# Macaron layer: LoRA-expert half feed-forwards around windowed grouped-query attention

A Trainium2 kernel in raw Bass, and a series of changes to it. Each change is traced through the code, then its result is given.

The kernel runs a half-step feed-forward part with LoRA experts, a windowed attention part and a second feed-forward part over 1024 tokens held in `x`. Matmul operands are split into a high and a low float32r part, and each product is taken in three passes. Attention goes through 8 groups of two halves with 8 slots each, which makes 128 units. In one slot PE projects for the next half, computes `scores` for the next unit into `S[s % 2]` and transposes the previous unit's `prob`, while ACT takes exponentials and high parts, VectorE takes minima, normalisation and low parts, and GpSimd works on rope products and low parts. All order between engines comes from counting semaphores such as `s_done`, `min_done`, `exp_done`, `norm_done`, `t_done` and `a_free`.

## The inputs

The reference program's inputs, by name, type and shape:

~~~text
L0_attn_x: float32 [4, 256, 512]
L0_attn_wq: float32 [512, 4096]
L0_attn_wk: float32 [512, 1024]
L0_attn_wv: float32 [512, 1024]
L0_attn_wo: float32 [4096, 512]
L0_ffn_W_base: float32 [512, 512]
L0_ffn_b_base: float32 [512]
L0_ffn_W_router: float32 [8, 512]
L0_ffn_lora_A: float32 [8, 16, 512]
L0_ffn_lora_B: float32 [8, 512, 16]
~~~

## The kernel

This version passes the check below. Parts that the changes do not touch are left out, as marked.

~~~python
from contextlib import ExitStack
import numpy as np
import concourse.bass as bass
import concourse.mybir as mybir
from concourse.alu_op_type import AluOpType as ALU
F32 = mybir.dt.float32
F32R = mybir.dt.float32r
I32 = mybir.dt.int32
ACT = mybir.ActivationFunctionType
P = 128
BATCH, SEQ, HID = 4, 256, 512
TOK = BATCH * SEQ
NT = TOK // P
KT = HID // P
HEADS, KV, DH = 32, 8, 128
G = HEADS // KV
WINDOW = 128
EXPERTS, RANK, OUT = 8, 16, 512
ER = EXPERTS * RANK
ARW = ER + EXPERTS
EPS = 1e-5
SCALE = DH ** -0.5
THETA = 10000.0
HALF = 512
HT = HALF // P
FAR = 3.0e38
FMAX = 3.4e38
RSQRT_MAGIC = 1597463007.0
NEWTON = 3
WARM = 7
RING = 5
SLOTS = 8
CHUNKS = (9,) * SLOTS
FIRST = [sum(CHUNKS[:s]) for s in range(SLOTS + 1)]
ENDS = {s: m for m in range(6) for s in range(SLOTS) if FIRST[s] < 12 * (m + 1) <= FIRST[s + 1]}
PASSES = ((0, 0), (0, 1), (1, 0))
assert WINDOW == P and SEQ == 2 * P and OUT == HID and G * DH == HID
def constants():
    ident = np.eye(P, dtype=np.float32)
    i, j = np.arange(P)[:, None], np.arange(P)[None, :]
    causal, past = j <= i, j > i
    mask = np.where(np.concatenate([causal, past, causal], axis=1), 0.0, FAR).astype(np.float32)
    side = np.stack([~causal.T, causal.T], axis=1).astype(np.float32)
    half = DH // 2
    inv = np.power(np.float32(THETA), -np.arange(half, dtype=np.float32) / np.float32(half)).astype(np.float32)
    ang = (inv[:, None] * np.arange(SEQ, dtype=np.float32)[None, :]).astype(np.float32)
    cos, sin = np.cos(ang).astype(np.float32), np.sin(ang).astype(np.float32)
    cos = np.concatenate([cos, cos], axis=0)
    sin = np.concatenate([-sin, sin], axis=0)
    neg = np.float32(-SCALE)
    rope = np.stack([cos, sin, neg * cos, neg * sin], axis=1).astype(np.float32)
    return ident, mask, np.ascontiguousarray(side), np.ascontiguousarray(rope)
def macaron(nc, x_in, wq, wk, wv, wo, w_base, b_base, w_router, lora_a, lora_b, ident_in, mask_in, side_in, rope_in, out):
    ctx = ExitStack()
    with ctx:
        def sb(name, shape, dt=F32):
            return ctx.enter_context(nc.sbuf_tensor(name, shape, dt))
        def sem(name):
            return ctx.enter_context(nc.semaphore(name))
# ... lines 60 to 109 left out
        wb_keep = [nc.dram_tensor(f"wb_keep_{s}", [P, KT, OUT], F32, kind="Internal").ap() for s in ("hi", "lo")]
        bank = [ctx.enter_context(nc.psum_tensor(f"bank{i}", [P, 512], F32)) for i in range(8)]
        A, S, T, O, C = bank[0:2], bank[2:4], bank[4], bank[5:7], bank[7]
        OUTB = [[[bank[4], bank[5]], [bank[6], bank[7]]], [[bank[0], bank[1]], [bank[6], bank[7]]]]
        def ht_bank(f, pr):
            if f == 0:
                return bank[2] if pr == NT // 2 - 1 else bank[0]
            return bank[4] if pr else bank[3]
        def xt_bank(ln, t):
            if ln == 1 and 4 <= t < 6:
                return S[t % 2]
            if ln == 1 and t >= 6 or ln == 2 and t >= 2:
                return bank[4 + t % 2]
            return A[t % 2]
        def xn_buf(ln, t):
            if ln == 1:
                return (prob, sm)[t % 2][:, :, P:3 * P]
            return swap[:, t % 2, :].rearrange("p (a n) -> p a n", a=2)
# ... lines 128 to 156 left out
        def wait(eng, s, n):
            if not isinstance(n, int) or n > 0:
                eng.wait_ge(s, n)
        def v_half(t, i):
            return t.rearrange("p (b i n) -> p b i n", b=2, i=2)[:, :, i, :]
        def wk_pos(g):
            return 10 * g
        def wq_pos(g, i):
            return 10 * g + 1 + i
        def wv_pos(g):
            return 10 * g + 5
        def wo_pos(g, i):
            return 10 * g + 6 + i
        def wk_lo(g):
            return 10 * g + 1
        def wq_lo(g, i):
            return 10 * g + 2 + i
        def wv_lo(g):
            return 10 * g + 6
        def wo_lo(g, i):
            return 10 * g + 7 + i
# ... lines 178 to 192 left out
        def _(sp):
# ... lines 194 to 201 left out
            for c in range(OUT // P):
                sp.dma_start(lbv[:, c, :, :], lora_b[:, c * P:(c + 1) * P, :].rearrange("e p r -> p e r")).then_inc(lbr_landed, 16)
            sp.dma_start(mask[:, :], mask_in).then_inc(tables_landed, 16)
            sp.dma_start(rope[:, :, :], rope_in).then_inc(tables_landed, 16)
            def piece(slot, src):
                sp.dma_start(raw[:, slot, :] if len(src.shape) == 2 else
                             raw[:, slot, :].rearrange("p (t n) -> p t n", t=KT), src).then_inc(raw_landed[slot], 16)
            def wk_src(w, g):
                return w[:, bass.ds(g * DH, DH)].rearrange("(t p) n -> p t n", p=P)
            def wq_src(g, i):
                return wq[i * P:(i + 1) * P, bass.ds(g * (G * DH), G * DH)]
            def group(g, last):
                order = [("o", i) for i in range(G)]
                if not last:
                    order += [("k", 0)] + [("q", i) for i in range(KT)] + [("v", 0)]
                for kind, i in order:
                    if kind == "k":
                        sp.wait_ge(conv_lo, wv_lo(g))
                        off, src = 4, wk_src(wk, g + 1)
                    elif kind == "o":
                        sp.wait_ge(conv_lo, wq_lo(g, i))
                        off, src = i, wo[bass.ds(g * (G * DH) + i * DH, DH), :]
                    elif kind == "q":
                        sp.wait_ge(conv_lo, wo_lo(g, i))
                        off, src = 5 + i, wq_src(g + 1, i)
                    else:
                        sp.wait_ge(conv_lo, wk_lo(g + 1))
                        off, src = 9, wk_src(wv, g + 1)
                    piece((6 + off) % RING, src)
# ... lines 231 to 243 left out
            sp.wait_ge(kept, 32)
            sp.wait_ge(s_done, SLOTS * (2 * KV - 1))
            for s in range(2):
                sp.dma_start(wb[s].bitcast(F32), wb_keep[s]).then_inc(refetched, 16)
# ... lines 248 to 253 left out
        def _(pool):
# ... lines 255 to 258 left out
            def bias(f, t):
                if f == 0 and t == 0:
                    pool.wait_ge(prep_hi, 8)
                pool.wait_ge(xn_done, NT * 2 * f + t + 1)
                nc.gpsimd.tensor_tensor(x[:, t, :], x[:, t, :], half_bias[:, :], ALU.add).then_inc(biased, 1)
            steps = [0]
            def then(ins):
                steps[0] += 1
                ins.then_inc(pool_step, 1)
                pool.wait_ge(pool_step, steps[0])
            def norm_rstd(ln, t0, t1):
                pool.wait_ge(aggr, NT * ln + t1)
                then(nc.gpsimd.tensor_scalar(shift[:, t0:t1], mv[:, t0:t1, 0], -1.0, None, ALU.mult))
                rstd_steps(nc.gpsimd, then, t0, t1)
                nc.gpsimd.tensor_tensor(shift[:, t0:t1], shift[:, t0:t1], rstd[:, t0:t1], ALU.mult).then_inc(rstd_done, 1)
            def split_lo(n, slot, hi, lo):
                pool.wait_ge(conv_hi, n + 1)
                src = raw[:, slot, :]
                if len(hi.shape) == 3:
                    src = src.rearrange("p (t n) -> p t n", t=KT)
                nc.gpsimd.tensor_tensor(lo, src, hi.bitcast(F32), ALU.subtract).then_inc(conv_lo, 1)
            def rope_sin(j, m):
                r = 5 * j + m
                w = swap[:, m % 2, :].rearrange("p (b s) -> p b s", b=2)
                tab = rope[:, 1 if m == 0 else 3, :].unsqueeze(1).broadcast_to([P, 2, SEQ])
                pool.wait_ge(swap_done, r + 1)
                nc.gpsimd.tensor_tensor(w, w, tab, ALU.mult).then_inc(t2_done, 1)
            def p_part(u, s):
                pool.wait_ge(ptlo_done, u + 1)
                pool.sem_inc(mask_turn, 1)
                h = s % G
                nc.gpsimd.affine_select(pT_both[:, :, 2, h, :], pT_both[:, :, 1, h, :].bitcast(F32),
                                        pattern=[[0, 2], [1, P]], compare_op=ALU.is_ge, fill=zero,
                                        base=0, channel_multiplier=-1).then_inc(parted, 1)
            def rope_lo(j, m, par):
                r = 5 * j + m
                hi = k[0][:, par, :] if m == 0 else q[0][:, par, m - 1, :]
                lo = k[1][:, par, :] if m == 0 else q[1][:, par, m - 1, :]
                pool.wait_ge(qhi_done, r + 1)
                nc.gpsimd.tensor_tensor(lo, rot[:, m % 2, :], hi.bitcast(F32), ALU.subtract).then_inc(qlo_done, 1)
            def weights(g, hf, s, last):
                if hf == 0 and s == 4:
                    for i in range(G):
                        split_lo(wo_pos(g, i), (6 + i) % RING, wo_s[0][:, i, :], wo_s[1][:, i, :])
                if hf == 0 and s == 5 and not last:
                    split_lo(wk_pos(g + 1), (6 + 4) % RING, wk_s[0][:, :, :], wk_s[1][:, :, :])
                if (hf, s) in ((0, 7), (1, 0)) and not last:
                    for i in ((0, 1) if hf == 0 else (2, 3)):
                        split_lo(wq_pos(g + 1, i), (6 + 5 + i) % RING, wq_s[0][:, i, :], wq_s[1][:, i, :])
                if hf == 1 and s == 2 and not last:
                    split_lo(wv_pos(g + 1), (6 + 9) % RING, wv_s[0][:, :, :], wv_s[1][:, :, :])
            def group(g, first, last):
                for hf in range(2):
                    for s in range(SLOTS):
                        split, m = (ENDS.get(c) if not (last and hf == 1) else None for c in (s - 1, s))
                        if m is not None and m < 5:
                            rope_sin(2 * g + hf + 1, m)
                        if last and hf == 1 and s in (1, 5):
                            norm_rstd(2, s // 2, s // 2 + 2)
                        if not (first and hf == 0 and s == 0):
                            p_part(16 * g + 8 * hf + s - 1, s - 1)
                        if split is not None and split < 5:
                            rope_lo(2 * g + hf + 1, split, 1 - hf)
                        weights(g, hf, s, last)
            norm_rstd(0, 2, 4)
            bias(0, 0)
            bias(0, 1)
            norm_rstd(0, 4, NT)
            bias(0, 2)
            bias(0, 3)
            split_lo(0, 0, wk_s[0][:, :, :], wk_s[1][:, :, :])
            norm_rstd(1, 0, 2)
# ... lines 331 to 353 left out
        def _(act):
# ... lines 355 to 358 left out
            def prepare_router():
                act.wait_ge(prep_tr, 1)
                nc.scalar.activation(ar[0][:, :, 0:ER], bank[2][:, :].rearrange("p (t n) -> p t n", t=KT),
                                     ACT.Copy).then_inc(prep_hi, 1)
                act.wait_ge(prep_tr, 2)
                nc.scalar.activation(ar[0][:, :, ER:ARW], bank[3][:, 0:KT * EXPERTS].rearrange("p (t n) -> p t n", t=KT),
                                     ACT.Copy).then_inc(prep_hi, 1)
            def prepare_dense(lo, hi):
                for d in range(lo, hi):
                    act.wait_ge(prep_tr, 3 + d)
                    nc.scalar.activation(wb[0][:, d, :], bank[4 + d][:, :], ACT.Copy).then_inc(prep_hi, 1)
            def prepare_lora_b():
                act.wait_ge(prep_tr, 7)
                nc.scalar.activation(lb[0][:, :], bank[6][:, :], ACT.Copy).then_inc(prep_hi, 1)
                act.wait_ge(prep_tr, 8)
                nc.scalar.activation(half_bias[:, :], bank[7][:, :], ACT.Copy, scale=0.5).then_inc(prep_hi, 1)
            def x_hi(ln, t):
                i = NT * ln + t
                act.wait_ge(tr_done, i + 1)
                nc.scalar.activation(xnT[0][:, :, t * P:(t + 1) * P],
                                     xt_bank(ln, t)[:, :].rearrange("p (c n) -> p c n", c=KT), ACT.Copy).then_inc(xhi_done, 1)
            def xn(ln, t):
                i = NT * ln + t
                wait(act, tr_done, i - 1)
                nc.scalar.activation(xn_buf(ln, t), x[:, t, :].rearrange("p (a n) -> p a n", a=2), ACT.Identity,
                                     bias=shift[:, t:t + 1], scale=rstd[:, t:t + 1]).then_inc(xn_done, 1)
            def ht_hi(f, pr):
                p = 4 * f + pr
                act.wait_ge(ht_done, p + 1)
                wait(act, out_done, NT * f + 2 * (pr - 1))
                nc.scalar.activation(oT[0][:, pr % 2, 0, 0:2, :], ht_bank(f, pr)[:, 0:2 * P].rearrange("p (i n) -> p i n", i=2),
                                     ACT.Copy).then_inc(hthi_done, 1)
            def router_copy(f, pr):
                p = 4 * f + pr
                act.wait_ge(ar_done, p + 1)
                for i in range(2):
                    last = nc.scalar.activation(ar_part[:, i, :], S[i][:, ARW:2 * ARW], ACT.Copy)
                last.then_inc(ar_copied, 1)
            def router_exp(f, pr):
                p = 4 * f + pr
                act.wait_ge(esub_done, p + 1)
                if p == 0:
                    act.wait_ge(preset, 3)
                nc.scalar.activation(ebuf[:, pr % 2, :, 0:EXPERTS], esub[:, :, :], ACT.Exp).then_inc(e_done, 1)
            def split_hi(n, slot, count, dst):
                act.wait_ge(raw_landed[slot], 16 * count)
                src = raw[:, slot, :]
                if len(dst.shape) == 3:
                    src = src.rearrange("p (t n) -> p t n", t=KT)
                nc.scalar.activation(dst, src, ACT.Copy).then_inc(conv_hi, 1)
            def weights(g, hf, s, last, part):
                def count(off):
                    return 2 * g + (6 + off) // RING + 1
                if hf == 0 and s == 4:
                    for i in part:
                        wait(act, c_done, 8 * g)
                        split_hi(wo_pos(g, i), (6 + i) % RING, count(i), wo_s[0][:, i, :])
                if hf == 0 and s == 5 and part[0] and not last:
                    act.wait_ge(a_done, 6 * (2 * g + 1) + 1)
                    split_hi(wk_pos(g + 1), (6 + 4) % RING, count(4), wk_s[0][:, :, :])
                if hf == 0 and s == 7 and not last:
                    for i in part:
                        act.wait_ge(a_done, 6 * (2 * g + 1) + 5)
                        split_hi(wq_pos(g + 1, i), (11 + i) % RING, count(5 + i), wq_s[0][:, i, :])
                if hf == 1 and s == 2 and part[0] and not last:
                    act.wait_ge(a_done, 6 * (2 * g + 1) + 6)
                    split_hi(wv_pos(g + 1), 15 % RING, count(9), wv_s[0][:, :, :])
            def rope_swap(j, m):
                r = 5 * j + m
                act.wait_ge(a_done, 6 * j + m + 1)
                wait(act, sum_done, {0: r, 1: r - 2}.get(m, r - 1))
                half = DH // 2
                for a, b in ((0, half), (half, 0)):
                    last = nc.scalar.activation(swap[a:a + half, m % 2, :], A[m % 2][b:b + half, :], ACT.Copy)
                    last.then_inc(swap_done, 1) if a else None
            def rope_hi(j, m, par):
                r = 5 * j + m
                hi = k[0][:, par, :] if m == 0 else q[0][:, par, m - 1, :]
                act.wait_ge(sum_done, r + 1)
                wait(act, s_done, SLOTS * (j - 1))
                nc.scalar.activation(hi, rot[:, m % 2, :], ACT.Copy).then_inc(qhi_done, 1)
            def v_copy(j):
                act.wait_ge(a_done, 6 * j + 6)
                act.wait_ge(sum_done, 5 * j + 4)
                nc.scalar.activation(v_half(swap[:, 1, :], 0), v_half(A[1][:, :], 0), ACT.Copy).then_inc(vcopy_done, 1)
            def v_hi(j, par):
                act.wait_ge(vt_done, j + 1)
                wait(act, pv_done, 4 * (j - 1))
                nc.scalar.activation(v[0][:, par, :, :], A[1][:, :].rearrange("p (t n) -> p t n", t=HT),
                                     ACT.Copy).then_inc(vhi_done, 1)
            def softmax_exp(u, s):
                act.wait_ge(min_done, u + 1)
                for i, (lo, hi) in enumerate(((0, P), (P, 2 * P))):
                    src = S[s % 2][:, 2 * P:3 * P] if i else sm[:, s % 2, 0:P]
                    last = nc.scalar.activation(S[s % 2][:, lo:hi], src, ACT.Exp,
                                                bias=nmax[:, s % 2, i:i + 1], scale=-1.0,
                                                accum_out=rsum[:, s % 2, i:i + 1])
                last.then_inc(exp_done, 1)
            def p_hi(u, s, beta):
                act.wait_ge(t_done, u + 1)
                wait(act, pv_done, 2 * beta)
                nc.scalar.activation(pT[0][:, 0:2, s % G, :], T[:, 0:2 * P].rearrange("p (c n) -> p c n", c=2),
                                     ACT.Copy).then_inc(pthi_done, 1)
            def o_hi(beta, par):
                for i in range(2):
                    act.wait_ge(pv_done, 2 * beta + i + 1)
                    wait(act, c_done, 2 * (beta - 1))
                    nc.scalar.activation(oT[0][:, par, i, :, :], O[i][:, :].rearrange("p (h n) -> p h n", h=G),
                                         ACT.Copy).then_inc(othi_done, 1)
            def group(g, first, last):
                for hf in range(2):
                    for s in range(SLOTS):
                        u, beta, b = 16 * g + 8 * hf + s, 4 * g + 2 * hf + s // G, s // G
                        start = first and hf == 0
                        softmax_exp(u, s)
                        if s == 0:
                            v_hi(2 * g + hf, hf)
                        weights(g, hf, s, last, (0, 1))
                        split, m = (ENDS.get(c) if not (last and hf == 1) else None for c in (s - 1, s))
                        if m == 5:
                            v_copy(2 * g + hf + 1)
                        elif m is not None:
                            rope_swap(2 * g + hf + 1, m)
                        if not (start and s == 0):
                            p_hi(u - 1, s - 1, beta - (s % G == 0))
                        if last and hf == 1 and s == 2:
                            act.wait_ge(sum_done, 5 * 2 * KV)
                            act.wait_ge(vt_done, 2 * KV)
                            act.wait_ge(rstd_done, 6)
                            xn(2, 0)
                            xn(2, 1)
                        if last and hf == 1 and s == 3:
                            x_hi(2, 0)
                            x_hi(2, 1)
                        if last and hf == 1 and s == 7:
                            act.wait_ge(rstd_done, 7)
                            xn(2, 2)
                            xn(2, 3)
                        if s % G == 1 and not (start and b == 0):
                            o_hi(beta - 1, (b + 1) % 2)
                        if split is not None and split < 5:
                            rope_hi(2 * g + hf + 1, split, 1 - hf)
                        weights(g, hf, s, last, (2, 3))
            act.wait_ge(warm_ready, 1)
            nc.scalar.activation(rsum[:, 0, 0:1], sm[:, 0, 0:1], ACT.Exp)
            prepare_router()
            prepare_dense(0, KT // 2)
            x_hi(0, 0)
            x_hi(0, 1)
            prepare_dense(KT // 2, KT)
            router_copy(0, 0)
# ... lines 510 to 595 left out
        def _(dve):
            steps = [0]
            def then(ins):
                steps[0] += 1
                ins.then_inc(step, 1)
                dve.wait_ge(step, steps[0])
# ... lines 602 to 610 left out
            def norm_rstd(ln, t0, t1):
                dve.wait_ge(aggr, NT * ln + t1)
                rstd_steps(nc.vector, then, t0, t1)
                if ln:
                    nc.vector.scalar_tensor_tensor(shift[:, t0:t1], mv[:, t0:t1, 0], -1.0, rstd[:, t0:t1],
                                                   ALU.mult, ALU.mult).then_inc(shift_done, 1)
            def norm(ln, t0, t1):
                for t in range(t0, t1):
                    norm_stats(ln, t)
                norm_rstd(ln, t0, t1)
            def xn(ln, t):
                nc.vector.tensor_scalar(xn_buf(ln, t), x[:, t, :].rearrange("p (a n) -> p a n", a=2), mv[:, t, 0:1], rstd[:, t:t + 1],
                                        ALU.subtract, ALU.mult).then_inc(xn_done, 1)
            def x_lo(ln, t):
                i = NT * ln + t
                dve.wait_ge(xhi_done, i + 1)
                c = slice(t * P, (t + 1) * P)
                nc.vector.tensor_tensor(xnT[1][:, :, c], xt_bank(ln, t)[:, :].rearrange("p (c n) -> p c n", c=KT),
                                        xnT[0][:, :, c].bitcast(F32), ALU.subtract).then_inc(xlo_done, 1)
            def router(f, pr):
# ... lines 631 to 639 left out
                nc.vector.tensor_tensor(esub[:, :, :], logits[:, :, :], top[:, :, 0:1].broadcast_to([P, 2, EXPERTS]),
                                        ALU.subtract).then_inc(esub_done, 1)
                wait(dve, ht_done, p)
                for i in range(2):
                    nc.vector.tensor_tensor(sm[:, i, 0:ER], S[i][:, 0:ER], ar_part[:, i, 0:ER], ALU.add)
# ... lines 645 to 665 left out
            def ht_lo(f, pr):
                p = 4 * f + pr
                dve.wait_ge(hthi_done, p + 1)
                nc.vector.tensor_tensor(oT[1][:, pr % 2, 0, 0:2, :], ht_bank(f, pr)[:, 0:2 * P].rearrange("p (i n) -> p i n", i=2),
                                        oT[0][:, pr % 2, 0, 0:2, :].bitcast(F32), ALU.subtract).then_inc(htlo_done, 1)
            def ffn_out(f, pr):
                for i in range(2):
                    t = 2 * pr + i
                    dve.wait_ge(out_done, NT * f + t + 1)
                    dve.wait_ge(biased, NT * f + t + 1)
                    nc.vector.scalar_tensor_tensor(x[:, t, :], OUTB[f][pr % 2][i][:, :], 0.5, x[:, t, :],
                                                   ALU.mult, ALU.add).then_inc(x_out, 1)
            def prepare_router():
                dve.wait_ge(prep_hi, 1)
                nc.vector.tensor_tensor(ar[1][:, :, 0:ER], bank[2][:, :].rearrange("p (t n) -> p t n", t=KT),
                                        ar[0][:, :, 0:ER].bitcast(F32), ALU.subtract).then_inc(prep_lo, 1)
                dve.wait_ge(prep_hi, 2)
                nc.vector.tensor_tensor(ar[1][:, :, ER:ARW], bank[3][:, 0:KT * EXPERTS].rearrange("p (t n) -> p t n", t=KT),
                                        ar[0][:, :, ER:ARW].bitcast(F32), ALU.subtract).then_inc(prep_lo, 1)
            def prepare_dense():
                for d in range(KT):
                    dve.wait_ge(prep_hi, 3 + d)
                    nc.vector.tensor_tensor(wb[1][:, d, :], bank[4 + d][:, :], wb[0][:, d, :].bitcast(F32),
                                            ALU.subtract).then_inc(prep_lo, 1)
            def prepare_lora_b():
                dve.wait_ge(prep_hi, 7)
                nc.vector.tensor_tensor(lb[1][:, :], bank[6][:, :], lb[0][:, :].bitcast(F32),
                                        ALU.subtract).then_inc(prep_lo, 1)
            def rope_cos(j, m):
                r = 5 * j + m
                dve.wait_ge(swap_done, r + 1)
                wait(dve, qlo_done, {0: r, 1: r - 2}.get(m, r - 1))
                nc.vector.tensor_tensor(rot[:, m % 2, :].rearrange("p (b s) -> p b s", b=2),
                                        A[m % 2][:, :].rearrange("p (b s) -> p b s", b=2),
                                        rope[:, 0 if m == 0 else 2, :].unsqueeze(1).broadcast_to([P, 2, SEQ]),
                                        ALU.mult).then_inc(a_free, 1)
            def rope_sum(j, m):
                r = 5 * j + m
                dve.wait_ge(t2_done, r + 1)
                dve.wait_ge(a_free, 6 * j + m + 1)
                nc.vector.tensor_tensor(rot[:, m % 2, :], rot[:, m % 2, :], swap[:, m % 2, :],
                                        ALU.add).then_inc(sum_done, 1)
            def v_diff(j):
                dve.wait_ge(vcopy_done, j + 1)
                nc.vector.tensor_tensor(v_half(swap[:, 1, :], 1), v_half(A[1][:, :], 1), v_half(swap[:, 1, :], 0),
                                        ALU.subtract).then_inc(vdiff_done, 1)
            def v_lo(j, par):
                dve.wait_ge(vhi_done, j + 1)
                nc.vector.tensor_tensor(v[1][:, par, :, :], A[1][:, :].rearrange("p (t n) -> p t n", t=HT),
                                        v[0][:, par, :, :].bitcast(F32), ALU.subtract).then_inc(a_free, 1)
            def softmax_min(u, s):
                dve.wait_ge(s_done, u + 1)
                wait(dve, exp_done, u - 1)
                sc = S[s % 2]
                nc.vector.tensor_tensor(sm[:, s % 2, 0:P], sc[:, P:2 * P], mask[:, 0:P], ALU.add).then_inc(part_done, 1)
                nc.vector.copy_predicated(sc[:, 2 * P:3 * P], mask[:, P:2 * P].bitcast(I32), sc[:, 3 * P:4 * P]).then_inc(part_done, 1)
                dve.wait_ge(part_done, 2 * u + 2)
                nc.vector.memset(gate[:, :], 0.0)
                nc.vector.tensor_tensor_reduce(sm[:, s % 2, 0:P], sc[:, 0:P], sm[:, s % 2, 0:P], 1.0, FMAX,
                                               ALU.add, ALU.min, nmax[:, s % 2, 0:1])
                nc.vector.tensor_reduce(nmax[:, s % 2, 1:2], sc[:, 2 * P:3 * P],
                                        axis=mybir.AxisListType.X, op=ALU.min).then_inc(min_done, 1)
            def softmax_norm(u, s):
                dve.wait_ge(exp_done, u + 1)
                nc.vector.reciprocal(rinv[:, s % 2, :], rsum[:, s % 2, :]).then_inc(rinv_done, 1)
                dve.wait_ge(rinv_done, u + 1)
                wait(dve, t_done, u - 1)
                nc.vector.tensor_tensor(prob[:, s % 2, 0:2 * P].rearrange("p (c n) -> p c n", c=2),
                                        S[s % 2][:, 0:2 * P].rearrange("p (c n) -> p c n", c=2),
                                        rinv[:, s % 2, :].unsqueeze(2).broadcast_to([P, 2, P]),
                                        ALU.mult).then_inc(norm_done, 1)
            def p_lo(u, s):
                dve.wait_ge(pthi_done, u + 1)
                nc.vector.tensor_tensor(pT[1][:, 0:2, s % G, :], T[:, 0:2 * P].rearrange("p (c n) -> p c n", c=2),
                                        pT[0][:, 0:2, s % G, :].bitcast(F32), ALU.subtract).then_inc(ptlo_done, 1)
            def o_lo(beta, par):
                for i in range(2):
                    dve.wait_ge(othi_done, 2 * beta + i + 1)
                    nc.vector.tensor_tensor(oT[1][:, par, i, :, :], O[i][:, :].rearrange("p (h n) -> p h n", h=G),
                                            oT[0][:, par, i, :, :].bitcast(F32), ALU.subtract).then_inc(otlo_done, 1)
            def x_add(beta, b, i):
                dve.wait_ge(c_done, 2 * beta + i + 1)
                wait(dve, x_added, 2 * beta + i)
                nc.vector.tensor_tensor(x[:, 2 * b + i, :], C[:, :], x[:, 2 * b + i, :], ALU.add).then_inc(x_added, 1)
            def ffn_start(s):
                if s in (0, 4):
                    norm_stats(2, s // 2)
                    norm_stats(2, s // 2 + 1)
                if s == 3:
                    x_lo(2, 0)
                    x_lo(2, 1)
            def group(g, first, last):
                for hf in range(2):
                    for s in range(SLOTS):
                        u, beta, b = 16 * g + 8 * hf + s, 4 * g + 2 * hf + s // G, 2 * hf + s // G
                        start = first and b == 0
                        split, m = (ENDS.get(c) if not (last and hf == 1) else None for c in (s - 1, s))
                        if s == 0 and not (last and hf == 1):
                            v_lo(2 * g + hf, hf)
                        if s % G == 3 and not start:
                            x_add(beta - 1, (b - 1) % BATCH, 0)
                        if s % G == 0 and not (first and b < 2):
                            x_add(beta - 2, (b - 2) % BATCH, 1)
                        softmax_norm(u, s)
                        if split is not None and split < 5:
                            rope_sum(2 * g + hf + 1, split)
                        if m is not None and m < 5:
                            rope_cos(2 * g + hf + 1, m)
                        if not (start and s == 0):
                            p_lo(u - 1, s - 1)
                        if m == 5:
                            v_diff(2 * g + hf + 1)
                        if s == 0 and last and hf == 1:
                            v_lo(2 * g + hf, hf)
                        if not (last and hf == 1 and s == SLOTS - 1):
                            softmax_min(u + 1, (s + 1) % SLOTS)
                        if s % G == 1 and not start:
                            o_lo(beta - 1, (b + 1) % 2)
                        if last and hf == 1:
                            ffn_start(s)
            nc.vector.memset(sm[:, 0, :], 0.0).then_inc(warm_ready, 1)
            norm(0, 0, 2)
            xn(0, 0)
# ... lines 789 to 868 left out
        def _(pe):
# ... lines 870 to 897 left out
            def x_transpose(ln, t):
                i = NT * ln + t
                pe.wait_ge(xn_done, i + 1)
                wait(pe, xlo_done, i - 1)
                for c in range(KT):
                    last = tp(xt_bank(ln, t)[:, c * P:(c + 1) * P], xn_buf(ln, t)[:, c // 2, c % 2 * P:(c % 2 + 1) * P], ident[:, :])
                last.then_inc(tr_done, 1)
            def lora_router(f, pr):
                for i in range(2):
                    c = slice((2 * pr + i) * P, (2 * pr + i + 1) * P)
                    pe.wait_ge(xhi_done, NT * 2 * f + 2 * pr + i + 1)
                    if f == 1 and pr == 0:
                        pe.wait_ge(norm_done, 16 * KV - 1 + i)
                    for d in range(KT):
                        mm(S[i][:, 0:2 * ARW], xnT[0][:, d, c], ar_both[:, d, :, :], start=(d == 0), stop=False)
                for i in range(2):
                    c = slice((2 * pr + i) * P, (2 * pr + i + 1) * P)
                    pe.wait_ge(xlo_done, NT * 2 * f + 2 * pr + i + 1)
                    for d in range(KT):
                        last = mm(S[i][:, 0:ARW], xnT[1][:, d, c], ar[0][:, d, :], start=False, stop=(d == KT - 1))
                last.then_inc(ar_done, 1)
            def dense(f, pr, lo=0, hi=24):
                for step_ in range(lo, hi):
                    i, n, d = step_ // 12, step_ % 12 // KT, step_ % KT
                    if step_ == 0 and pr >= 2:
                        pe.wait_ge(x_out, NT * f + 2 * pr - 2)
                    a, b = PASSES[n]
                    mm(OUTB[f][pr % 2][i][:, :], xnT[a][:, d, (2 * pr + i) * P:(2 * pr + i + 1) * P], wb[b][:, d, :],
                       start=(n == 0 and d == 0), stop=False)
            def h_transpose(f, pr):
                p = 4 * f + pr
                pe.wait_ge(hw_done, p + 1)
                if ht_bank(f, pr) in (bank[0], bank[4]):
                    pe.wait_ge(xlo_done, NT * 2 * f + min(2 * pr + 3, NT))
                for i in range(2):
                    last = tp(ht_bank(f, pr)[:, i * P:(i + 1) * P], sm[:, i, 0:ER], ident[:, :])
                last.then_inc(ht_done, 1)
            def lora_out(f, pr):
                pe.wait_ge(htlo_done, 4 * f + pr + 1)
                for i in range(2):
                    for n, (a, b) in enumerate(PASSES):
                        last = mm(OUTB[f][pr % 2][i][:, :], oT[a][:, pr % 2, 0, i, :], lb[b][:, :],
                                  start=False, stop=(n == 2))
                    last.then_inc(out_done, 1)
            def project(j, hf, lo, hi, g):
                for n in range(lo, hi):
                    m, i = n // 12, n % 12
                    if i == 0:
                        wait(pe, a_free, 6 * j + m - 1)
                    if hf == 0 and i == 0 and m in (0, 1, 5):
                        pe.wait_ge(conv_hi, {0: wk_pos(g), 1: wq_pos(g, KT - 1), 5: wv_pos(g)}[m] + 1)
                    if hf == 0 and i == 2 * KT and m in (0, 1, 5):
                        pe.wait_ge(conv_lo, {0: wk_lo(g), 1: wq_lo(g, KT - 1), 5: wv_lo(g)}[m])
                    a, b = PASSES[i // KT]
                    d = i % KT
                    w = wk_s[a][:, d, :] if m == 0 else wv_s[a][:, d, :] if m == 5 else wq_s[a][:, d, (m - 1) * DH:m * DH]
                    last = mm(A[m % 2][:, :], w, xnT[b][:, d, hf * HALF:(hf + 1) * HALF],
                              start=(i == 0), stop=(i == 11))
                    if i == 11:
                        last.then_inc(a_done, 1)
            def v_transpose(j):
                pe.wait_ge(vdiff_done, j + 1)
                for t in range(HT):
                    last = tp(A[1][:, t * DH:(t + 1) * DH], swap[:, 1, t * P:(t + 1) * P], ident[:, :])
                last.then_inc(vt_done, 1)
            def scores(u, s, j, hf):
                b, h = s // G, s % G
                pe.wait_ge(qlo_done, 5 * j + 2 + h)
                wait(pe, norm_done, u - 1)
                q0, q1 = (slice(b * SEQ + i * P, b * SEQ + (i + 1) * P) for i in range(2))
                mm(S[s % 2][:, 0:2 * P], q[0][:, hf, h, q0], k_both[:, :, hf, q0], start=True, stop=False)
                mm(S[s % 2][:, 0:P], q[1][:, hf, h, q0], k[0][:, hf, q0], start=False, stop=True)
                for n, (a, c) in enumerate(PASSES):
                    last = mm(S[s % 2][:, 2 * P:4 * P], q[a][:, hf, h, q1], k[c][:, hf, b * SEQ:(b + 1) * SEQ],
                              start=(n == 0), stop=(n == 2))
                last.then_inc(s_done, 1)
            def p_transpose(u, s):
                pe.wait_ge(norm_done, u + 1)
                wait(pe, ptlo_done, u)
                for c in range(2):
                    last = tp(T[:, c * P:(c + 1) * P], prob[:, s % 2, c * P:(c + 1) * P], ident[:, :])
                last.then_inc(t_done, 1)
            def values(beta, par, b, j):
                pe.wait_ge(a_free, 6 * j + 6)
                pe.wait_ge(ptlo_done, 4 * beta + 4)
                wait(pe, otlo_done, 2 * beta)
                for i, blocks in enumerate((((0, 0),), ((1, 0), (2, 1)))):
                    todo = [(blk, kb, a, c) for blk, kb in blocks for a, c in PASSES]
# ... lines 986 to 991 left out
            def out_project(beta, par, i, g):
                pe.wait_ge(conv_hi, wo_pos(g, G - 1) + 1)
                pe.wait_ge(othi_done, 2 * beta + i + 1)
                wait(pe, x_added, 2 * beta + i)
                for n, (a, c) in enumerate(((0, 0), (0, 1), (1, 0))):
                    if c:
# ... lines 998 to 1001 left out
                        last = mm(C[:, :], oT[a][:, par, i, h, :], wo_s[c][:, h, :],
                                  start=(h == 0 and n == 0), stop=(h == G - 1 and n == 2))
                last.then_inc(c_done, 1)
            def group(g, first, last):
                for hf in range(2):
                    j = 2 * g + hf
                    for s in range(SLOTS):
                        u, beta, b = 16 * g + 8 * hf + s, 4 * g + 2 * hf + s // G, 2 * hf + s // G
                        start = first and b == 0
                        if s == 0 and not start:
                            v_transpose(j)
                        if start and s == 0:
                            pe.wait_ge(xlo_done, 2 * NT)
                        if not (last and hf == 1):
                            project(j + 1, 1 - hf, FIRST[s], FIRST[s + 1], g + hf)
                        elif s >= 4:
                            if s == 4:
                                pe.wait_ge(refetched, 32)
                                pe.wait_ge(xlo_done, 2 * NT + 2)
                            dense(1, 0, 6 * (s - 4), 6 * (s - 3))
                        if s == 0 and start:
                            v_transpose(j)
                        prev_hf = ((b - 1) % BATCH) // 2
                        if s < SLOTS - 1:
                            scores(u + 1, s + 1, j, hf)
                        elif not (last and hf == 1):
                            scores(u + 1, 0, j + 1, 1 - hf)
                        if not (start and s == 0):
                            p_transpose(u - 1, s - 1)
                        if last and hf == 1 and s == 3:
                            x_transpose(2, 0)
                            x_transpose(2, 1)
                        if s % G == 1 and not start:
                            values(beta - 1, prev_hf, (b - 1) % 2, j - (s < G))
                        if s % G >= 2 and not start:
                            out_project(beta - 1, (b - 1) % 2, s % G - 2, g if b else g - 1)
            prepare()
            x_transpose(0, 0)
            x_transpose(0, 1)
            pe.wait_ge(prep_lo, 2)
# ... lines 1042 to 1112 left out
_INS = ["L0_attn_x", "L0_attn_wq", "L0_attn_wk", "L0_attn_wv", "L0_attn_wo", "L0_ffn_W_base", "L0_ffn_b_base",
        "L0_ffn_W_router", "L0_ffn_lora_A", "L0_ffn_lora_B"]
def kernel(**inputs):
# ... lines 1116 to 1123 left out
    for name, a in arrays.items():
        args.append(nc.dram_tensor(name, a.shape, mybir.dt.from_np(a.dtype), kind="ExternalInput").ap())
    args.append(nc.dram_tensor("out", (BATCH, SEQ, HID), F32, kind="ExternalOutput").ap())
# ... lines 1127 to 1130 left out
~~~

## The check

Each version is built for the chip and then run in the instruction-level simulator with its race detector on. The run must end, and the outputs must be finite and agree with the reference within bounds. A version can fail by a data race (a PSUM bank conflict among them), a semaphore race, a deadlock, NaN or inf, wrong values, a read of memory that it has not written, or a refusal by the build. The simulator fills memory that was never written with NaN and refuses most reads of bytes that still belong to an earlier tile.

## Change 1, to the kernel above

~~~diff
--- before.py
+++ after.py
@@ -448,9 +448,10 @@
                                      ACT.Copy).then_inc(vhi_done, 1)
             def softmax_exp(u, s):
                 act.wait_ge(min_done, u + 1)
+                wait(act, t_done, u - 1)
                 for i, (lo, hi) in enumerate(((0, P), (P, 2 * P))):
-                    src = S[s % 2][:, 2 * P:3 * P] if i else sm[:, s % 2, 0:P]
-                    last = nc.scalar.activation(S[s % 2][:, lo:hi], src, ACT.Exp,
+                    src = prob[:, s % 2, 2 * P:3 * P] if i else sm[:, s % 2, 0:P]
+                    last = nc.scalar.activation(prob[:, s % 2, lo:hi], src, ACT.Exp,
                                                 bias=nmax[:, s % 2, i:i + 1], scale=-1.0,
                                                 accum_out=rsum[:, s % 2, i:i + 1])
                 last.then_inc(exp_done, 1)
~~~

The change makes `softmax_exp` write both exponential blocks into `prob`, take the second block's input from `prob[:, s % 2, 2 * P:3 * P]`, and wait on `t_done` first. Two things are to be checked: whether `softmax_norm` reads its exponentials from the buffer that `softmax_exp` fills, and whether `prob[:, s % 2, 2 * P:3 * P]` holds the unit's selected scores when `softmax_exp` reads it.

`softmax_norm(u, s)` waits for `exp_done` to reach `u + 1`, multiplies `S[s % 2][:, 0:2 * P]` by `rinv` and writes `prob[:, s % 2, 0:2 * P]`. `softmax_exp` now puts its two exponential blocks into `prob[:, s % 2, lo:hi]`, columns 0:128 and 128:256. Columns 0:256 of `S[s % 2]` still hold the raw products of `q` and `k` that the matmuls of `scores` left there. `softmax_norm` therefore overwrites the exponentials with raw scores times a reciprocal, and `p_transpose(u)`, behind `norm_done` at `u + 1`, takes those as probabilities.

The selected scores of the second block are made by `copy_predicated` into `sc[:, 2 * P:3 * P]`, which is `S`. `prob[:, :, P:3 * P]` is what `xn_buf(1, t)` hands to even token tiles, so columns 256:384 hold layer-norm rows. The second block's sum in `rsum` is built from them.

The new wait on `t_done` at `u - 1` covers `p_transpose(u - 2)`, so the order is kept while the data are wrong. Attention adds wrong values to `x`.

Verdict: it gives wrong values.

Result: the version gave wrong values.

~~~text
output 0 (4, 256, 512): relative error 4.085e+00 (under 2e-2 is asked for); farthest at (2, 0, 110): 113.59255981445312 for -4.561931133270264
~~~

## Change 2, to the kernel above

This one passes the check and is taken as given; a later change starts from it.

~~~diff
--- before.py
+++ after.py
@@ -907,7 +907,7 @@
                     c = slice((2 * pr + i) * P, (2 * pr + i + 1) * P)
                     pe.wait_ge(xhi_done, NT * 2 * f + 2 * pr + i + 1)
                     if f == 1 and pr == 0:
-                        pe.wait_ge(norm_done, 16 * KV - 1 + i)
+                        pe.wait_ge(min_done, 16 * KV - 1 + i)
                     for d in range(KT):
                         mm(S[i][:, 0:2 * ARW], xnT[0][:, d, c], ar_both[:, d, :, :], start=(d == 0), stop=False)
                 for i in range(2):
~~~

## Change 3, on top of change 2

This one passes the check and is taken as given; a later change starts from it.

~~~diff
--- before.py
+++ after.py
@@ -448,9 +448,10 @@
                                      ACT.Copy).then_inc(vhi_done, 1)
             def softmax_exp(u, s):
                 act.wait_ge(min_done, u + 1)
+                wait(act, t_done, u - 1)
                 for i, (lo, hi) in enumerate(((0, P), (P, 2 * P))):
-                    src = S[s % 2][:, 2 * P:3 * P] if i else sm[:, s % 2, 0:P]
-                    last = nc.scalar.activation(S[s % 2][:, lo:hi], src, ACT.Exp,
+                    src = prob[:, s % 2, 2 * P:3 * P] if i else sm[:, s % 2, 0:P]
+                    last = nc.scalar.activation(prob[:, s % 2, lo:hi], src, ACT.Exp,
                                                 bias=nmax[:, s % 2, i:i + 1], scale=-1.0,
                                                 accum_out=rsum[:, s % 2, i:i + 1])
                 last.then_inc(exp_done, 1)
@@ -718,22 +719,22 @@
                 wait(dve, exp_done, u - 1)
                 sc = S[s % 2]
                 nc.vector.tensor_tensor(sm[:, s % 2, 0:P], sc[:, P:2 * P], mask[:, 0:P], ALU.add).then_inc(part_done, 1)
-                nc.vector.copy_predicated(sc[:, 2 * P:3 * P], mask[:, P:2 * P].bitcast(I32), sc[:, 3 * P:4 * P]).then_inc(part_done, 1)
+                nc.vector.tensor_tensor_reduce(sm[:, s % 2, P:3 * P], sc[:, 2 * P:4 * P], mask[:, P:3 * P],
+                                               1.0, FMAX, ALU.add, ALU.min, nmax[:, s % 2, 1:2]).then_inc(part_done, 1)
                 dve.wait_ge(part_done, 2 * u + 2)
                 nc.vector.memset(gate[:, :], 0.0)
                 nc.vector.tensor_tensor_reduce(sm[:, s % 2, 0:P], sc[:, 0:P], sm[:, s % 2, 0:P], 1.0, FMAX,
                                                ALU.add, ALU.min, nmax[:, s % 2, 0:1])
-                nc.vector.tensor_reduce(nmax[:, s % 2, 1:2], sc[:, 2 * P:3 * P],
+                nc.vector.tensor_reduce(prob[:, s % 2, 2 * P:3 * P], sm[:, s % 2, P:3 * P].rearrange("p (a n) -> p n a", a=2),
                                         axis=mybir.AxisListType.X, op=ALU.min).then_inc(min_done, 1)
             def softmax_norm(u, s):
                 dve.wait_ge(exp_done, u + 1)
                 nc.vector.reciprocal(rinv[:, s % 2, :], rsum[:, s % 2, :]).then_inc(rinv_done, 1)
                 dve.wait_ge(rinv_done, u + 1)
-                wait(dve, t_done, u - 1)
-                nc.vector.tensor_tensor(prob[:, s % 2, 0:2 * P].rearrange("p (c n) -> p c n", c=2),
-                                        S[s % 2][:, 0:2 * P].rearrange("p (c n) -> p c n", c=2),
-                                        rinv[:, s % 2, :].unsqueeze(2).broadcast_to([P, 2, P]),
-                                        ALU.mult).then_inc(norm_done, 1)
+                for i, (lo, hi) in enumerate(((0, P), (P, 2 * P))):
+                    last = nc.vector.tensor_scalar(prob[:, s % 2, lo:hi], prob[:, s % 2, lo:hi],
+                                                   rinv[:, s % 2, i:i + 1], None, ALU.mult)
+                last.then_inc(norm_done, 1)
             def p_lo(u, s):
                 dve.wait_ge(pthi_done, u + 1)
                 nc.vector.tensor_tensor(pT[1][:, 0:2, s % G, :], T[:, 0:2 * P].rearrange("p (c n) -> p c n", c=2),
~~~

## Change 4, to the kernel above

~~~diff
--- before.py
+++ after.py
@@ -31,8 +31,21 @@
 RING = 5
 SLOTS = 8
 CHUNKS = (9,) * SLOTS
-FIRST = [sum(CHUNKS[:s]) for s in range(SLOTS + 1)]
-ENDS = {s: m for m in range(6) for s in range(SLOTS) if FIRST[s] < 12 * (m + 1) <= FIRST[s + 1]}
+FIRST_HALF = (9,) * SLOTS
+LAST_HALVES = ((8, 7, 8, 7, 8, 7, 8, 7), (6, 6, 0, 0, 0, 0, 0, 0))
+def spread(first, last, hf):
+    before = sum(LAST_HALVES[0]) if last and hf else 0
+    chunks = LAST_HALVES[hf] if last else FIRST_HALF if first and hf == 0 else CHUNKS
+    return [before + sum(chunks[:s]) for s in range(SLOTS + 1)]
+def ended(first, last, hf, s):
+    if s < 0:
+        return ended(first, last, 0, SLOTS - 1) if hf else None
+    pos = spread(first, last, hf)
+    return next((m for m in range(6) if pos[s] < 12 * (m + 1) <= pos[s + 1]), None)
+def v_slot(last, hf):
+    return 2 if last and hf else 0
+def target(g, last, hf):
+    return 2 * g + 1 if last else 2 * g + hf + 1
 PASSES = ((0, 0), (0, 1), (1, 0))
 assert WINDOW == P and SEQ == 2 * P and OUT == HID and G * DH == HID
 def constants():
@@ -310,15 +323,15 @@
             def group(g, first, last):
                 for hf in range(2):
                     for s in range(SLOTS):
-                        split, m = (ENDS.get(c) if not (last and hf == 1) else None for c in (s - 1, s))
+                        split, m = (ended(first, last, hf, c) for c in (s - 1, s))
                         if m is not None and m < 5:
-                            rope_sin(2 * g + hf + 1, m)
+                            rope_sin(target(g, last, hf), m)
                         if last and hf == 1 and s in (1, 5):
                             norm_rstd(2, s // 2, s // 2 + 2)
                         if not (first and hf == 0 and s == 0):
                             p_part(16 * g + 8 * hf + s - 1, s - 1)
                         if split is not None and split < 5:
-                            rope_lo(2 * g + hf + 1, split, 1 - hf)
+                            rope_lo(target(g, last, hf), split, 1 - hf)
                         weights(g, hf, s, last)
             norm_rstd(0, 2, 4)
             bias(0, 0)
@@ -471,14 +484,14 @@
                         u, beta, b = 16 * g + 8 * hf + s, 4 * g + 2 * hf + s // G, s // G
                         start = first and hf == 0
                         softmax_exp(u, s)
-                        if s == 0:
+                        if s == v_slot(last, hf):
                             v_hi(2 * g + hf, hf)
                         weights(g, hf, s, last, (0, 1))
-                        split, m = (ENDS.get(c) if not (last and hf == 1) else None for c in (s - 1, s))
+                        split, m = (ended(first, last, hf, c) for c in (s - 1, s))
                         if m == 5:
-                            v_copy(2 * g + hf + 1)
+                            v_copy(target(g, last, hf))
                         elif m is not None:
-                            rope_swap(2 * g + hf + 1, m)
+                            rope_swap(target(g, last, hf), m)
                         if not (start and s == 0):
                             p_hi(u - 1, s - 1, beta - (s % G == 0))
                         if last and hf == 1 and s == 2:
@@ -497,7 +510,7 @@
                         if s % G == 1 and not (start and b == 0):
                             o_hi(beta - 1, (b + 1) % 2)
                         if split is not None and split < 5:
-                            rope_hi(2 * g + hf + 1, split, 1 - hf)
+                            rope_hi(target(g, last, hf), split, 1 - hf)
                         weights(g, hf, s, last, (2, 3))
             act.wait_ge(warm_ready, 1)
             nc.scalar.activation(rsum[:, 0, 0:1], sm[:, 0, 0:1], ACT.Exp)
@@ -759,8 +772,8 @@
                     for s in range(SLOTS):
                         u, beta, b = 16 * g + 8 * hf + s, 4 * g + 2 * hf + s // G, 2 * hf + s // G
                         start = first and b == 0
-                        split, m = (ENDS.get(c) if not (last and hf == 1) else None for c in (s - 1, s))
-                        if s == 0 and not (last and hf == 1):
+                        split, m = (ended(first, last, hf, c) for c in (s - 1, s))
+                        if s == v_slot(last, hf) and not (last and hf == 1):
                             v_lo(2 * g + hf, hf)
                         if s % G == 3 and not start:
                             x_add(beta - 1, (b - 1) % BATCH, 0)
@@ -768,14 +781,14 @@
                             x_add(beta - 2, (b - 2) % BATCH, 1)
                         softmax_norm(u, s)
                         if split is not None and split < 5:
-                            rope_sum(2 * g + hf + 1, split)
+                            rope_sum(target(g, last, hf), split)
                         if m is not None and m < 5:
-                            rope_cos(2 * g + hf + 1, m)
+                            rope_cos(target(g, last, hf), m)
                         if not (start and s == 0):
                             p_lo(u - 1, s - 1)
                         if m == 5:
-                            v_diff(2 * g + hf + 1)
-                        if s == 0 and last and hf == 1:
+                            v_diff(target(g, last, hf))
+                        if s == v_slot(last, hf) and last and hf == 1:
                             v_lo(2 * g + hf, hf)
                         if not (last and hf == 1 and s == SLOTS - 1):
                             softmax_min(u + 1, (s + 1) % SLOTS)
@@ -1008,13 +1021,13 @@
                     for s in range(SLOTS):
                         u, beta, b = 16 * g + 8 * hf + s, 4 * g + 2 * hf + s // G, 2 * hf + s // G
                         start = first and b == 0
-                        if s == 0 and not start:
+                        if s == v_slot(last, hf) and not start:
                             v_transpose(j)
                         if start and s == 0:
                             pe.wait_ge(xlo_done, 2 * NT)
-                        if not (last and hf == 1):
-                            project(j + 1, 1 - hf, FIRST[s], FIRST[s + 1], g + hf)
-                        elif s >= 4:
+                        pos = spread(first, last, hf)
+                        project(target(g, last, hf), 1 if last else 1 - hf, pos[s], pos[s + 1], g if last else g + hf)
+                        if last and hf == 1 and s >= 4:
                             if s == 4:
                                 pe.wait_ge(refetched, 32)
                                 pe.wait_ge(xlo_done, 2 * NT + 2)
~~~

The change spreads the last group's projection over both halves, moves its last V transpose to slot 2, and keeps `1 - hf` as the index given to `rope_hi` and `rope_lo`. Two things are to be checked: whether `v_lo` has finished reading `A[1]` before `x_transpose(2, 1)` writes it, and whether each head of the last projection lands in the half of `q` that `scores` reads.

`v_slot` puts `v_lo(15, 1)` in slot 2 of the last half, behind `softmax_norm(122)` and `p_lo(121)` on VectorE. `x_transpose(2, 1)` writes the same `A[1]` in PE's slot 3, after `norm_done` 123 and `ptlo_done` 122, which those two earlier lines raise. `a_free` 96 is first asked for in slot 5, so that read and write are unordered: a fault, in slot 3.

Half 0's chunks sum to 60, so m = 4 ends in its slot 7 and is split in slot 0 of half 1. There `1 - hf` is 0, and `rope_hi(15, 4, 0)` writes `q[0][:, 0, 3, :]`, while `scores` reads index 1. SP refills `wb` once `s_done` reaches 120, which fits bytes that `scores` reads up to unit 119; the lines that place `wb` are left out. `wb[s]` has 2048 values per partition, as `q[s][:, 0]` has; `k[s][:, 0]` has 512.

`rope_hi` waits for `sum_done` 80 and `s_done` 112, never `refetched`, and the two waits in front of the refill, on `kept` and `s_done`, do not stand behind `qhi_done` 80. Two unordered writes meet in `q[0]`. This comes first, since ACT issues it before the `xn(2, 1)` that `x_transpose(2, 1)` needs.

Verdict: it fails with a data race.

Result: the version failed with a data race.

~~~text
RaceCondition: Single-core race (core 0)
WRITE(q_hi) without proper synchronization with prior op WRITE(q_hi) that updates wb_refetched to 16, but this WRITE only waited on wb_refetched >= 0. The prior op is SDMA packets on HWDGE queue of SP (qSPDynamicHW) engines 0,1,2,3,4,5,6,7,8,9,10,11,12,13,14,15 (#95 on engine 0).
Prior Instruction I-203 :  SP DMACopy wait:S[scores_done]>=120 out=[dt.float32@q_hi_set:[[4096, 128], [1, 2048]]] in=[dt.float32@wb_keep_hi_set:[[2048, 128], [1, 2048]]] queue=qSPDynamicHW mode=Copy oob_is_err=True cce_op=AluOpType.bypass single_packet=False ant_dge_precooked=True  update:S[wb_refetched]+=16
[cut]
~~~

## Change 5, on top of change 3

~~~diff
--- before.py
+++ after.py
@@ -908,7 +908,7 @@
                     c = slice((2 * pr + i) * P, (2 * pr + i + 1) * P)
                     pe.wait_ge(xhi_done, NT * 2 * f + 2 * pr + i + 1)
                     if f == 1 and pr == 0:
-                        pe.wait_ge(min_done, 16 * KV - 1 + i)
+                        pe.wait_ge(norm_done, 16 * KV - 1 + i)
                     for d in range(KT):
                         mm(S[i][:, 0:2 * ARW], xnT[0][:, d, c], ar_both[:, d, :, :], start=(d == 0), stop=False)
                 for i in range(2):
@@ -964,7 +964,7 @@
             def scores(u, s, j, hf):
                 b, h = s // G, s % G
                 pe.wait_ge(qlo_done, 5 * j + 2 + h)
-                wait(pe, norm_done, u - 1)
+                wait(pe, min_done, u - 1)
                 q0, q1 = (slice(b * SEQ + i * P, b * SEQ + (i + 1) * P) for i in range(2))
                 mm(S[s % 2][:, 0:2 * P], q[0][:, hf, h, q0], k_both[:, :, hf, q0], start=True, stop=False)
                 mm(S[s % 2][:, 0:P], q[1][:, hf, h, q0], k[0][:, hf, q0], start=False, stop=True)
~~~

The change makes `scores` wait on `min_done` in place of `norm_done`, and makes `lora_router` wait on `norm_done` in place of `min_done`, with counts unchanged. Two things are to be checked: whether the `norm_done` counts in `lora_router` are reached and cover the last reads of `S[0]` and `S[1]`, and whether `min_done` at `u - 1` covers every read of `S[s % 2]` for unit `u - 2`.

`softmax_norm` raises `norm_done` once per unit through `last.then_inc(norm_done, 1)`, and there are 16 * 8 = 128 units. `16 * KV - 1 + i` is 127 for `S[0]` and 128 for `S[1]`; unit 126 uses `S[0]` and unit 127 uses `S[1]`. `softmax_norm(126)` waits for `exp_done` 127 and `softmax_exp(126)` for `min_done` 127, so 127 lies behind the last softmax read of `S[0]`; 128 does the same for `S[1]`. Count 128 is reachable: unit 127 needs `scores(127)`, `t_done` 126 from `p_transpose(125)` and `c_done` 61 from `out_project`, all issued by PE in slot 6 of the last half.

`scores(u)` writes the bank of unit `u - 2`. Its reads are the three lines of `softmax_min` on `sc`: two raise `part_done`, awaited at `2 * u + 2`, and the third precedes the `tensor_reduce` that raises `min_done` on VectorE's strict FIFO queue, as the Trainium skill's PSUM page has it. `min_done` at `u - 1` means units 0 to `u - 2` are through. `softmax_exp` and `softmax_norm` work on `sm` and `prob`, so no other softmax read of that bank is open.

Verdict: it passes the check.

Result: the version passed the check.
